# Software-pipelining the router's logit path and moment/normalise loops, issuing attention row normalisation one step earlier, and clearing out unused names

A Trainium2 kernel in raw Bass, reviewed for correctness before it was run.

## The reference

~~~python
import numpy as np
import jax
import jax.numpy as jnp
def _softmax(x, axis=-1):
    return jax.nn.softmax(x, axis=axis)
def _gelu(x):
    return jax.nn.gelu(x, approximate=True)
def _silu(x):
    return jax.nn.silu(x)
def _sigmoid(x):
    return jax.nn.sigmoid(x)
def _layernorm(x, axis=-1, eps=1e-05):
    m = jnp.mean(x, axis=axis, keepdims=True)
    v = jnp.var(x, axis=axis, keepdims=True)
    return (x - m) / jnp.sqrt(v + eps)
def _scatter_add(tgt, idx, src, axis=0):
    return tgt.at[idx].add(src)
def _segment_sum(src, seg, n):
    return jax.ops.segment_sum(src, seg, n)
kernel_name = 'mk_vit_tower_cls_d1_tok_img2048_r4_5ffa75'
def setup_inputs(seed: int=0):
    np.random.seed(seed)
    _w = jnp.asarray
    def _rec_inputs():
        import jax
        import jax.numpy as jnp
        _rk = jax.random.key(seed)
        x = -0.00340659 + 1.00146 * jax.random.normal(jax.random.fold_in(_rk, 1), (8, 256, 64, 2), jnp.float32)
        cls_tok = 0.02 * jax.random.normal(jax.random.fold_in(_rk, 5), (1, 1, 512), jnp.float32)
        return (x, cls_tok)
    x, cls_tok = _rec_inputs()
    def _L0_tok_setup():
        import jax, jax.numpy as jnp
        import numpy as np
        CH, H, N, N_SSM, SEQ_L = (1, 256, 64, 256, 512)
        def _kernel(C_ri, log_dt, B_ri, inv_A_real, A_imag, L):
            C = C_ri[..., 0] + 1j * C_ri[..., 1]
            B = B_ri[..., 0] + 1j * B_ri[..., 1]
            A = -jnp.exp(inv_A_real) + 1j * A_imag
            rep = log_dt.shape[0] // inv_A_real.shape[0]
            B = jnp.tile(B, (rep, 1))
            A = jnp.tile(A, (rep, 1))
            dt = jnp.exp(log_dt)
            dtA = A * dt[:, None]
            Ct = B[None] * C / (1.0 - dtA / 2) * dt[:, None]
            dA = (1.0 + dtA / 2) / (1.0 - dtA / 2)
            dA_log = jnp.log(dA)
            l = jnp.arange(L, dtype=jnp.float32)
            V = jnp.exp(dA_log[:, :, None] * l)
            K = 2.0 * jnp.einsum('chn,hnl->chl', Ct, V).real
            return K
        key = jax.random.key(seed)
        ks = jax.random.split(key, 5)
        return {'C_ri': jax.random.normal(ks[0], (CH, H, N, 2), dtype=jnp.float32), 'log_dt': jax.random.normal(ks[1], (H,), dtype=jnp.float32), 'B_ri': jax.random.normal(ks[2], (N_SSM, N, 2), dtype=jnp.float32), 'inv_A_real': jax.random.normal(ks[3], (N_SSM, N), dtype=jnp.float32), 'A_imag': jax.random.normal(ks[4], (N_SSM, N), dtype=jnp.float32), 'L': SEQ_L}
    _L0_tok_all = _L0_tok_setup()
    _L0_tok_in = {k: v for k, v in _L0_tok_all.items() if k in ('log_dt', 'B_ri', 'inv_A_real', 'A_imag')}
    del _L0_tok_all
    def _L0_attn_setup():
        import jax, jax.numpy as jnp
        import numpy as np
        NUM_HEADS = 16
        key = jax.random.key(seed)
        k0, k1, k2 = jax.random.split(key, 3)
        B, S, D = (2, 512, 512)
        hd = D // NUM_HEADS
        hidden_states = jax.random.normal(k0, (B, S, D), dtype=jnp.float32)
        c_attn_w = jax.random.normal(k1, (D + 2 * hd, D), dtype=jnp.float32) * 0.02
        c_attn_b = jnp.zeros((D + 2 * hd,), dtype=jnp.float32)
        c_proj_w = jax.random.normal(k2, (D, D), dtype=jnp.float32) * 0.02
        c_proj_b = jnp.zeros((D,), dtype=jnp.float32)
        return {'hidden_states': hidden_states, 'c_attn_w': c_attn_w, 'c_attn_b': c_attn_b, 'c_proj_w': c_proj_w, 'c_proj_b': c_proj_b}
    _L0_attn_all = _L0_attn_setup()
    _L0_attn_in = {k: v for k, v in _L0_attn_all.items() if k in ('c_attn_w', 'c_attn_b', 'c_proj_w', 'c_proj_b')}
    del _L0_attn_all
    def _L0_ffn_setup():
        import jax, jax.numpy as jnp
        import numpy as np
        B, S, D = (2, 512, 512)
        I = 256
        E = 32
        K = 4
        NS = 1
        ALPHA = 7.0
        def _clamped_swiglu(x, wg, wu, wd):
            g = jnp.clip(x @ wg.T, -ALPHA, ALPHA)
            u = jnp.clip(x @ wu.T, -ALPHA, ALPHA)
            return jax.nn.silu(g) * u @ wd.T
        key = jax.random.key(seed)
        ks = jax.random.split(key, 9)
        s = 0.02
        return {'hidden': jax.random.normal(ks[0], (B, S, D), jnp.float32), 'router_w': jax.random.normal(ks[1], (E, D), jnp.float32) * s, 'expert_bias': jax.random.normal(ks[2], (E,), jnp.float32) * s, 'gate_w': jax.random.normal(ks[3], (E, I, D), jnp.float32) * s, 'up_w': jax.random.normal(ks[4], (E, I, D), jnp.float32) * s, 'down_w': jax.random.normal(ks[5], (E, D, I), jnp.float32) * s, 'shared_gate_w': jax.random.normal(ks[6], (NS * I, D), jnp.float32) * s, 'shared_up_w': jax.random.normal(ks[7], (NS * I, D), jnp.float32) * s, 'shared_down_w': jax.random.normal(ks[8], (D, NS * I), jnp.float32) * s}
    _L0_ffn_all = _L0_ffn_setup()
    _L0_ffn_in = {k: v for k, v in _L0_ffn_all.items() if k in ('router_w', 'expert_bias', 'gate_w', 'up_w', 'down_w', 'shared_gate_w', 'shared_up_w', 'shared_down_w')}
    del _L0_ffn_all
    return {'x': x, 'cls_tok': cls_tok, 'L0_tok_log_dt': _L0_tok_in['log_dt'], 'L0_tok_B_ri': _L0_tok_in['B_ri'], 'L0_tok_inv_A_real': _L0_tok_in['inv_A_real'], 'L0_tok_A_imag': _L0_tok_in['A_imag'], 'L0_attn_c_attn_w': _L0_attn_in['c_attn_w'], 'L0_attn_c_attn_b': _L0_attn_in['c_attn_b'], 'L0_attn_c_proj_w': _L0_attn_in['c_proj_w'], 'L0_attn_c_proj_b': _L0_attn_in['c_proj_b'], 'L0_ffn_router_w': _L0_ffn_in['router_w'], 'L0_ffn_expert_bias': _L0_ffn_in['expert_bias'], 'L0_ffn_gate_w': _L0_ffn_in['gate_w'], 'L0_ffn_up_w': _L0_ffn_in['up_w'], 'L0_ffn_down_w': _L0_ffn_in['down_w'], 'L0_ffn_shared_gate_w': _L0_ffn_in['shared_gate_w'], 'L0_ffn_shared_up_w': _L0_ffn_in['shared_up_w'], 'L0_ffn_shared_down_w': _L0_ffn_in['shared_down_w']}
def reference(x, cls_tok, L0_tok_log_dt, L0_tok_B_ri, L0_tok_inv_A_real, L0_tok_A_imag, L0_attn_c_attn_w, L0_attn_c_attn_b, L0_attn_c_proj_w, L0_attn_c_proj_b, L0_ffn_router_w, L0_ffn_expert_bias, L0_ffn_gate_w, L0_ffn_up_w, L0_ffn_down_w, L0_ffn_shared_gate_w, L0_ffn_shared_up_w, L0_ffn_shared_down_w):
    import jax
    import jax.numpy as jnp
    def _L0_tok_ref(C_ri, log_dt, B_ri, inv_A_real, A_imag, L):
        import jax, jax.numpy as jnp
        import numpy as np
        CH, H, N, N_SSM, SEQ_L = (1, 256, 64, 256, 512)
        def _kernel(C_ri, log_dt, B_ri, inv_A_real, A_imag, L):
            C = C_ri[..., 0] + 1j * C_ri[..., 1]
            B = B_ri[..., 0] + 1j * B_ri[..., 1]
            A = -jnp.exp(inv_A_real) + 1j * A_imag
            rep = log_dt.shape[0] // inv_A_real.shape[0]
            B = jnp.tile(B, (rep, 1))
            A = jnp.tile(A, (rep, 1))
            dt = jnp.exp(log_dt)
            dtA = A * dt[:, None]
            Ct = B[None] * C / (1.0 - dtA / 2) * dt[:, None]
            dA = (1.0 + dtA / 2) / (1.0 - dtA / 2)
            dA_log = jnp.log(dA)
            l = jnp.arange(L, dtype=jnp.float32)
            V = jnp.exp(dA_log[:, :, None] * l)
            K = 2.0 * jnp.einsum('chn,hnl->chl', Ct, V).real
            return K
        return _kernel(C_ri, log_dt, B_ri, inv_A_real, A_imag, L)
    def _L0_attn_ref(hidden_states, c_attn_w, c_attn_b, c_proj_w, c_proj_b):
        import jax, jax.numpy as jnp
        import numpy as np
        NUM_HEADS = 16
        B, S, D = hidden_states.shape
        H = NUM_HEADS
        hd = D // H
        scale = hd ** (-0.5)
        qkv = hidden_states @ c_attn_w.T + c_attn_b
        q = qkv[..., :D].reshape(B, S, H, hd)
        k = qkv[..., D:D + hd]
        v = qkv[..., D + hd:]
        scores = jnp.einsum('bqhd,bkd->bhqk', q, k) * scale
        causal = jnp.tril(jnp.ones((S, S), dtype=bool))
        scores = jnp.where(causal, scores, jnp.finfo(scores.dtype).min)
        attn = jax.nn.softmax(scores, axis=-1)
        ctx = jnp.einsum('bhqk,bkd->bqhd', attn, v).reshape(B, S, D)
        out = ctx @ c_proj_w.T + c_proj_b
        return out
    def _L0_ffn_ref(hidden, router_w, expert_bias, gate_w, up_w, down_w, shared_gate_w, shared_up_w, shared_down_w):
        import jax, jax.numpy as jnp
        import numpy as np
        B, S, D = (2, 512, 512)
        I = 256
        E = 32
        K = 4
        NS = 1
        ALPHA = 7.0
        def _clamped_swiglu(x, wg, wu, wd):
            g = jnp.clip(x @ wg.T, -ALPHA, ALPHA)
            u = jnp.clip(x @ wu.T, -ALPHA, ALPHA)
            return jax.nn.silu(g) * u @ wd.T
        Bb, Ss, Dd = hidden.shape
        flat = hidden.reshape(-1, Dd)
        T = flat.shape[0]
        logits = flat @ router_w.T
        scores = jnp.sqrt(jax.nn.softplus(logits))
        _, idx = jax.lax.top_k(scores + expert_bias, K)
        topv = jnp.take_along_axis(scores, idx, axis=1)
        topv = topv / (topv.sum(axis=-1, keepdims=True) + 1e-20)
        probs = jnp.zeros((T, E), flat.dtype).at[jnp.arange(T)[:, None], idx].set(topv)
        def body(acc, xs):
            wg, wu, wd, p = xs
            return (acc + p[:, None] * _clamped_swiglu(flat, wg, wu, wd), None)
        out, _ = jax.lax.scan(body, jnp.zeros_like(flat), (gate_w, up_w, down_w, probs.T))
        out = out + _clamped_swiglu(flat, shared_gate_w, shared_up_w, shared_down_w)
        return out.reshape(Bb, Ss, Dd)
    h = _L0_tok_ref(x, L0_tok_log_dt, L0_tok_B_ri, L0_tok_inv_A_real, L0_tok_A_imag, 512)
    h = jnp.concatenate([jnp.broadcast_to(cls_tok, (h.shape[0], 1, h.shape[2])), h], axis=1)
    h = h + _L0_attn_ref(_layernorm(h, axis=-1), L0_attn_c_attn_w, L0_attn_c_attn_b, L0_attn_c_proj_w, L0_attn_c_proj_b)
    h = h + _L0_ffn_ref(_layernorm(h, axis=-1), L0_ffn_router_w, L0_ffn_expert_bias, L0_ffn_gate_w, L0_ffn_up_w, L0_ffn_down_w, L0_ffn_shared_gate_w, L0_ffn_shared_up_w, L0_ffn_shared_down_w)
    return h
_drawn_inputs = setup_inputs
def setup_inputs(seed=0):
    import zlib
    import numpy as np
    out = dict(_drawn_inputs(seed))
    spreads = {'L0_attn_c_attn_b': (0.0, 0.1), 'L0_attn_c_proj_b': (0.0, 0.1)}
    factors = {'cls_tok': 4.591,
     'L0_ffn_router_w': 4.091,
     'L0_ffn_expert_bias': 8.0,
     'L0_ffn_gate_w': 3.907,
     'L0_ffn_up_w': 3.867,
     'L0_ffn_down_w': 3.874,
     'L0_ffn_shared_gate_w': 2.841,
     'L0_ffn_shared_up_w': 2.854,
     'L0_ffn_shared_down_w': 2.846}
    for name, (base, spread) in spreads.items():
        noise = np.random.default_rng([zlib.crc32(name.encode()), seed]).standard_normal(out[name].shape)
        drawn = base * np.exp(spread * noise) if base else spread * noise
        out[name] = jnp.asarray(drawn.astype(out[name].dtype))
    for name, factor in factors.items():
        out[name] = (out[name] * factor).astype(out[name].dtype)
    return out
~~~

## The kernel before

This version passed the check below.

Parts that the change does not touch are left out, as marked.

~~~python
from contextlib import ExitStack
import numpy as np
import concourse.bass as bass
from concourse import mybir
NCH = 8
SEQ = 512
DM = 512
HD = 32
EPS = 1e-5
NEXP = 32
FF = 256
ALPHA = 7.0
NT = 17
TOKENS = 128 * (NT - 1) + NCH
SLOTS = TOKENS * 4 // 128 + NEXP
NS = SLOTS + 5
WBUF = 4
UN = 4
def exponential(V, done, out, x, t, k, scale):
    ALU = mybir.AluOpType
    ROUND = 1.5 * 2.0 ** 23
    LN2_HI = 0.693359375
# ... lines 23 to 37 left out
def ssm_stage(nc, T, preload):
    f32 = mybir.dt.float32
    ALU = mybir.AluOpType
    ACT = mybir.ActivationFunctionType
    NI = 128
    IC = 16
    CHUNKS = NI // IC
    LB = 64
    LA = SEQ // LB
    AC = LA * NCH
    PW = 9
    with ExitStack() as ctx:
        sb = lambda name, shape, dt=f32: ctx.enter_context(nc.sbuf_tensor(name, shape, dt))
        sem = lambda name: ctx.enter_context(nc.semaphore(name))
# ... lines 52 to 63 left out
        kb = [sb(f"ssm_k{n}", [128, IC, LB]) for n in range(2)]
        ps = [ctx.enter_context(nc.psum_tensor(f"ssm_ps{n}", [128, IC, LB], f32)) for n in range(2)]
        in_ready = sem("ssm_in_ready")
        preloaded = sem("ssm_preloaded")
        dve_step = sem("ssm_dve_step")
        pool_step = sem("ssm_pool_step")
        v_free = [sem(f"ssm_v_free{n}") for n in range(2)]
        q_free = [sem(f"ssm_q_free{n}") for n in range(2)]
        ps_free = [sem(f"ssm_ps_free{n}") for n in range(2)]
        q_ready = sem("ssm_q_ready")
        prod_ready = sem("ssm_prod_ready")
        turn = sem("ssm_turn")
        k_ready = sem("ssm_k_ready")
        k_free = [sem(f"ssm_k_free{n}") for n in range(2)]
        k_stored = [sem(f"ssm_k_stored{n}") for n in range(2)]
        z_steps = []
        block = ctx.enter_context(nc.Block())
        @block.sync
        def _(sp):
            sp.dma_start(par[:, 1:, :], T["ssm_par"]).then_inc(in_ready, 16)
            for p in range(2):
                sp.dma_start(par[64 * p:64 * p + 64, 0, :],
                             T["log_dt"][p:p + 1, :].partition_broadcast(64)).then_inc(in_ready, 16)
            sp.dma_start(cri[:], T["c_ri"]).then_inc(in_ready, 16)
            for tile, source in preload:
                sp.dma_start(tile, source).then_inc(preloaded, 16)
            with sp.Fori(0, CHUNKS // 2) as it:
                for n in range(2):
# ... lines 92 to 94 left out
                    sp.sem_inc(k_free[n], 1)
            sp.wait_ge(preloaded, 16 * len(preload))
        @block.scalar
        def _(act):
# ... lines 99 to 101 left out
            with act.Fori(0, CHUNKS // 2) as it:
                for n in range(2):
                    act.wait_ge(prod_ready, it * 2 + n + 1)
                    act.wait_ge(k_free[n], it + 1)
                    nc.scalar.copy(kb[n][:], ps[n][:]).then_inc(k_ready, 1)
                    act.wait_ge(k_ready, it * 2 + n + 1)
                    act.sem_inc(ps_free[n], 1)
        @block.vector
        def _(dve):
            V = nc.vector
# ... lines 112 to 116 left out
            w = lambda k: wk[:, k, :]
            dve.wait_ge(in_ready, 64)
            exponential(V, done, ex[:], par[:, 0:2, :], wk[:, 0:2, :], wk[:, 2:4, :], exi[:])
            dt_, dec = ex[:, 0, :], ex[:, 1, :]
# ... lines 121 to 184 left out
        def _(pool):
            P = nc.gpsimd
# ... lines 187 to 210 left out
        def _(pe):
# ... lines 212 to 215 left out
            with pe.Fori(0, CHUNKS // 2) as it:
                for n in range(2):
                    pe.wait_ge(dve_step, it * (2 * v_chunk) + base + (n + 1) * v_chunk)
                    pe.wait_ge(pool_step, it * (2 * q_chunk) + (n + 1) * q_chunk)
                    pe.wait_ge(ps_free[n], it + 1)
                    pe.sem_inc(turn, 1)
# ... lines 222 to 231 left out
def attention_inputs(nc, ctx, T, H):
# ... lines 233 to 239 left out
    tiles = {n: ctx.enter_context(nc.sbuf_tensor("at_" + n, s, mybir.dt.float32)) for n, s in shapes.items()}
    loads = [(t[:], T[n].partition_broadcast(128) if n == "bo" else T[n]) for n, t in tiles.items()]
    return tuple(tiles.values()), loads + [(H[:, NT - 1, :], T["cls"].partition_broadcast(128))]
def attention_stage(nc, T, H, inputs):
    f32, bf16, fr = mybir.dt.float32, mybir.dt.bfloat16, mybir.dt.float32r
    ALU, ACT, AX = mybir.AluOpType, mybir.ActivationFunctionType, mybir.AxisListType
    KC = DM // 128
    NB = 4
    STEPS = 2 * NB
    ITERS = NCH // NB
    GROUPS = 4 * STEPS
    NK = 1 + 2 * 128
    CLS = 2 * NCH
    SCALE = float(HD) ** -0.5
# ... lines 254 to 264 left out
    TP = {use: k for k, use in enumerate(tp_order())}
    TP_USES = len(TP) // 2
# ... lines 267 to 274 left out
    QK = {use: k for k, use in enumerate(qk_order())}
    QK_USES = len(QK)
    with ExitStack() as ctx:
        sb = lambda name, shape, dt=f32: ctx.enter_context(nc.sbuf_tensor("at_" + name, shape, dt))
        pb = lambda name, shape, dt=f32: ctx.enter_context(nc.psum_tensor("at_" + name, shape, dt))
        sem = lambda name: ctx.enter_context(nc.semaphore("at_" + name))
# ... lines 281 to 308 left out
        rb = sb("rb", [128, 512])
        ctxT = sb("ctxT", [128, 512])
        S = [pb(f"S{m}", [128, 512]) for m in range(4)]
        tp = [pb(f"tp{k}", [128, 512]) for k in range(2)]
        qk = pb("qk", [128, 512])
        cx = pb("cx", [128, 512])
        banks = (qk, cx)
        dve_step, act_step, pool_step = sem("dve_step"), sem("act_step"), sem("pool_step")
        var_ready, rstd_ready = sem("var_ready"), sem("rstd_ready")
        xn_ready, xn_free = sem("xn_ready"), sem("xn_free")
        hb_ready = sem("hb_ready")
        tp_full = [sem(f"tp_full{k}") for k in range(2)]
        tp_free = [sem(f"tp_free{k}") for k in range(2)]
        qk_full, qk_free = sem("qk_full"), sem("qk_free")
        sc_full, max_done, exp_done = sem("sc_full"), sem("max_done"), sem("exp_done")
        pg_read, p0_done = sem("pg_read"), sem("p0_done")
        rec_ready, rb_ready = sem("rec_ready"), sem("rb_ready")
        pv_done, ctx_ready = sem("pv_done"), sem("ctx_ready")
        wh_ready, wl_ready, xh_ready = sem("wh_ready"), sem("wl_ready"), sem("xh_ready")
        high_ready, keys_ready, ch_ready, ctx_split = sem("high_ready"), sem("keys_ready"), sem("ch_ready"), sem("ctx_split")
        stats, aggr = sem("stats"), sem("aggr")
        load = [sem(f"load{k}") for k in range(4)]
        tile_ready = sem("tile_ready")
        cls_step = sem("cls_step")
        turn, dve_turn, pool_turn = sem("turn"), sem("dve_turn"), sem("pool_turn")
        def transposed(it, use):
            k = TP[use]
            return k % 2, it * TP_USES + k // 2 + 1
        with nc.Block() as block:
            @block.sync
            def _(sp):
                for t in range(2 * NCH):
# ... lines 341 to 343 left out
                    if t >= 4:
                        sp.wait_ge(load[t % 4], 16 * (t // 4))
                        sp.sem_inc(tile_ready, 1)
                    sp.dma_start(dst, src).then_inc(load[t % 4], 16)
                for n in range(4):
                    sp.wait_ge(load[n], 16 * NCH // 2)
                    sp.sem_inc(tile_ready, 1)
            @block.tensor
            def _(pe):
                pe.wait_ge(xn_ready, 1)
                for kc in range(KC):
                    last = nc.tensor.transpose(tp[0][:, kc * 128:(kc + 1) * 128], xn[:, 0, kc * 128:(kc + 1) * 128], ident[:])
# ... lines 356 to 369 left out
                with pe.Fori(0, ITERS) as it:
                    def project_in(b):
                        for p in range(2):
                            bank, uses = transposed(it, ("x", b, p))
                            pe.wait_ge(xn_ready, it * (2 * NB) + 2 * b + p + 2)
                            pe.wait_ge(tp_free[bank], uses)
                            for kc in range(KC):
# ... lines 377 to 399 left out
                    def scores(n, j):
                        b, p, g = n // 2, n % 2, 4 * n + j
                        for m in range(4):
                            pe.wait_ge(exp_done, it * (4 * GROUPS) + 4 * g + m + 1)
                            if p == 1 and j == 0 and m == 0:
                                pe.wait_ge(keys_ready, it * (2 * NB) + 2 * b + 2)
                            pe.sem_inc(turn, 1)
                            keys = 129 if p == 0 else NK
# ... lines 408 to 416 left out
                    def transpose_probs(g):
                        n, j = divmod(g, 4)
                        pe.wait_ge(exp_done, it * (4 * GROUPS) + 4 * g + 8)
                        for kc in range(1 + n % 2):
                            bank, uses = transposed(it, ("p", g, kc))
# ... lines 422 to 428 left out
                    def context(n):
                        b, p = n // 2, n % 2
                        bank, uses = transposed(it, ("r", n, 0))
                        pe.wait_ge(rec_ready, it * STEPS + n + 1)
                        pe.wait_ge(p0_done, it * GROUPS + 4 * n + 6)
                        pe.wait_ge(tp_free[bank], uses)
                        pe.sem_inc(turn, 1)
# ... lines 436 to 481 left out
            def _(act):
                A = nc.scalar
                A.copy(wh[:], watt[:]).then_inc(wh_ready, 1)
                A.copy(oh[:], wo[:]).then_inc(wh_ready, 1)
                act.wait_ge(cls_step, 1)
                A.copy(xT[:], tp[0][:].rearrange("p (k t) -> p k t", k=KC)).then_inc(act_step, 1)
                act.wait_ge(cls_step, 2)
                act.wait_ge(pool_step, 2)
                act.wait_ge(dve_step, 1)
                for b in range(2):
                    for j in range(4):
                        rows = slice(32 * j, 32 * j + 32)
                        A.activation(kz[rows, b, j, 0:1], qk[rows, 0:1], ACT.Identity, bias=bias[rows, 4:5])
                A.activation(kT[:, 0, 0:1], qk[:, 0:1], ACT.Identity, bias=bias[:, 4:5])
                A.activation(kT[:, 1, 0:1], qk[:, 0:1], ACT.Identity, bias=bias[:, 4:5]).then_inc(act_step, 1)
                A.activation(v0[:], qk[:, 128:256], ACT.Identity, bias=bias[:, 5:6]).then_inc(act_step, 1)
                act.wait_ge(dve_step, 4)
                act.sem_inc(tp_free[0], 1)
                act.sem_inc(exp_done, 4)
                with act.Fori(0, ITERS) as it:
                    def evacuate(use, dst, view, *waits):
                        bank, uses = transposed(it, use)
                        if bank == 0:
                            act.wait_ge(tp_full[0], uses)
                            A.copy(dst, view(tp[0])).then_inc(tp_free[0], 1)
                    def project_in(b):
                        for p in range(2):
                            bank, uses = transposed(it, ("x", b, p))
                            act.wait_ge(tp_full[bank], uses)
                            A.copy(xh[:, :, 128 * p:128 * p + 128],
                                   tp[bank][:].rearrange("p (k t) -> p k t", k=KC)).then_inc(xh_ready, 1)
                        for m in range(6):
# ... lines 514 to 524 left out
                            else:
                                dst = kT[:, b % 2, 1:NK] if m == 4 else vT[:]
                                A.activation(dst, src, ACT.Identity, bias=bias[:, m:m + 1]).then_inc(qk_free, 1)
                        evacuate(("v", b, 0), vtok[:, b % 2], lambda t: t[:, 0:256].rearrange("p (k d) -> p k d", k=2)[:, :, 0:HD])
                    def probs(n, j):
                        g = 4 * n + j
                        act.wait_ge(pg_read, it * GROUPS + g + 1)
                        act.wait_ge(p0_done, it * GROUPS + g + 1)
                        for m in range(4):
                            keys = 129 if n % 2 == 0 else NK
                            act.wait_ge(max_done, it * (4 * GROUPS) + 4 * g + m + 1)
                            if m == 0 and j == 0:
                                act.wait_ge(pv_done, it * STEPS + n + 1)
# ... lines 538 to 545 left out
                    def context(n):
                        evacuate(("r", n, 0), rp[:, n % 2, :], lambda t: t[:, 0:128])
                        act.wait_ge(qk_full, it * QK_USES + QK[("rb", n, 0)] + 1)
                        act.wait_ge(ctx_ready, it * STEPS + n + 1)
                        A.copy(rb[:], qk[:]).then_inc(qk_free, 1)
                    def split_context(n):
                        act.wait_ge(ctx_ready, it * STEPS + n + 2)
                        A.copy(ch[:], ctxT[:]).then_inc(ch_ready, 1)
                    for n in range(STEPS):
                        if n % 2 == 0:
# ... lines 556 to 568 left out
            def _(dve):
                V = nc.vector
# ... lines 571 to 575 left out
                V.memset(power[:], -0.5).then_inc(dve_step, 1)
                def moments(tiles, count):
                    for q, h in enumerate(tiles):
                        V.bn_stats(st6[:, q, :], h).then_inc(stats, 1)
# ... lines 580 to 584 left out
                    dve.sem_inc(dve_turn, 1)
                    V.tensor_scalar(ve[:, 0:len(tiles)], mv[:, 0:len(tiles), 1], 1.0, EPS, ALU.mult, ALU.add).then_inc(var_ready, 1)
                def normalize(q, h):
                    V.tensor_scalar(xn[:, q, :], h, mv[:, q, 0:1], rstd[:, q:q + 1], ALU.subtract, ALU.mult).then_inc(xn_ready, 1)
                moments([H[:, CLS, :]], 1)
                dve.wait_ge(rstd_ready, 1)
# ... lines 591 to 604 left out
                with dve.Fori(0, ITERS) as it:
                    def evacuate(use, dst, view):
                        bank, uses = transposed(it, use)
                        if bank == 1:
                            dve.wait_ge(tp_full[1], uses)
                            V.tensor_copy(dst, view(tp[1])).then_inc(tp_free[1], 1)
                    def tile(b, p):
                        return H[:, bass.ds(it * (2 * NB) + 2 * b + p, 1), :].rearrange("q o d -> q (o d)")
                    def batch_moments(b):
                        k = it * (2 * NB) + 2 * b
                        dve.wait_ge(tile_ready, k + 2)
                        dve.wait_ge(xn_ready, k + 1)
                        dve.sem_inc(dve_turn, 1)
                        moments([tile(b, 0), tile(b, 1)], k + 3)
                    def rows(b):
                        k = it * (2 * NB) + 2 * b
                        dve.wait_ge(rstd_ready, it * NB + b + 2)
                        for p in range(2):
                            if b == 0:
# ... lines 624 to 629 left out
                    def first_column(g):
                        n, j = divmod(g, 4)
                        if j == 0:
                            dve.wait_ge(pv_done, it * STEPS + n + 1)
                        dve.wait_ge(exp_done, it * (4 * GROUPS) + 4 * g + 8)
                        dve.sem_inc(dve_turn, 1)
                        V.tensor_copy(r2[:, n % 2, 32 + 4 * j:36 + 4 * j],
                                      pg[:, g % 2, :, 0:1].rearrange("q m o -> q (m o)")).then_inc(p0_done, 1)
                    def project_in(b):
                        for p in range(2):
                            bank, uses = transposed(it, ("x", b, p))
                            dve.wait_ge(xh_ready, it * (2 * NB) + 2 * b + p + 1)
                            part = xh[:, :, 128 * p:128 * p + 128]
                            V.tensor_tensor(xl[:, :, 128 * p:128 * p + 128],
# ... lines 644 to 646 left out
                    def maxima(n, j):
                        g = 4 * n + j
                        for m in range(4):
                            keys = 129 if n % 2 == 0 else NK
                            dve.wait_ge(sc_full, it * (4 * GROUPS) + 4 * g + m + 1)
                            dve.wait_ge(exp_done, it * (4 * GROUPS) + 4 * g + m + 1)
                            V.tensor_reduce(out=nmax[:, m:m + 1], in_=S[m][:, 0:keys], axis=AX.X, op=ALU.max,
                                            negate=True).then_inc(max_done, 1)
# ... lines 655 to 660 left out
                    def reciprocals(n):
                        dve.wait_ge(exp_done, it * (4 * GROUPS) + 16 * n + 16 + 4)
                        V.reciprocal(r2[:, n % 2, 0:16], r2[:, n % 2, 0:16]).then_inc(rec_ready, 1)
                    def context(n):
                        evacuate(("r", n, 0), rp[:, n % 2, :], lambda t: t[:, 0:128])
# ... lines 666 to 680 left out
                    for n in range(STEPS):
                        if n % 2 == 0:
                            project_in(n // 2)
                        for j in range(4):
# ... lines 685 to 687 left out
                            if 4 * n + j > 0:
                                first_column(4 * n + j - 1)
                                take_probs(4 * n + j - 1)
                            if j == 0 and n > 0:
                                reciprocals(n - 1)
                            if j == 1 and n > 0:
                                context(n - 1)
                            if j == 2 and n > 0:
                                split_context(n - 1)
                            if j == 2 and n % 2 == 1 and n // 2 + 1 < NB:
                                rows(n // 2 + 1)
                            if j == 3 and n > 0:
                                project_out(n - 1)
                    first_column(GROUPS - 1)
                    take_probs(GROUPS - 1)
                    reciprocals(STEPS - 1)
                    context(STEPS - 1)
                    split_context(STEPS - 1)
                    project_out(STEPS - 1)
            @block.gpsimd
            def _(pool):
                P = nc.gpsimd
                def inverse_root(tiles, count):
                    pool.wait_ge(var_ready, count)
                    P.tensor_tensor(rstd[:, 0:tiles], ve[:, 0:tiles], power[:].to_broadcast([128, tiles]),
                                    ALU.pow).then_inc(rstd_ready, 1)
                P.tensor_scalar(bias[:, 0:4], bias[:, 0:4], SCALE, None, ALU.mult).then_inc(pool_step, 2)
                pool.wait_ge(dve_step, 1)
                inverse_root(1, 1)
# ... lines 717 to 722 left out
                with pool.Fori(0, ITERS) as it:
                    def rows(b):
                        for p in range(2):
                            k = it * (2 * NB) + 2 * b + p
                            pool.wait_ge(xn_ready, k + 2)
                            pool.sem_inc(pool_turn, 1)
                            h = H[:, bass.ds(k, 1), :].rearrange("q o d -> q (o d)")
                            P.tensor_tensor(h, h, bo[:], ALU.add).then_inc(hb_ready, 1)
                    def split_keys(b):
# ... lines 732 to 734 left out
                        P.tensor_copy(kp[:, 0], kT[:, b % 2]).then_inc(high_ready, 1)
                        pool.wait_ge(high_ready, it * (3 * NB) + 3 * b + 2)
                        pool.sem_inc(pool_turn, 1)
                        P.tensor_tensor(ql[:, b % 2], qT[:, b % 2, :, 128:256], qh[:, b % 2].bitcast(f32), ALU.subtract)
                        P.tensor_tensor(kp[:, 1], kT[:, b % 2], kp[:, 0].bitcast(f32), ALU.subtract).then_inc(high_ready, 1)
                        pool.wait_ge(high_ready, it * (3 * NB) + 3 * b + 3)
                        pool.sem_inc(pool_turn, 1)
                        for part, k_ in enumerate((kh, kl)):
                            P.tensor_tensor(k_[:, b % 2], kp[:, part].bitcast(f32).unsqueeze(1).to_broadcast([128, 4, NK + 1]),
                                            quad[:].unsqueeze(2).to_broadcast([128, 4, NK + 1]), ALU.mult).then_inc(keys_ready, 1)
                        pool.wait_ge(keys_ready, it * (2 * NB) + 2 * b + 2)
                    for b in range(NB):
                        inverse_root(2, it * NB + b + 2)
                        rows(b)
                        split_keys(b)
def route_stage(nc, T, H, slot_info, slot_rows):
    f32, bf16, i32, u32 = mybir.dt.float32, mybir.dt.bfloat16, mybir.dt.int32, mybir.dt.uint32
    ALU, ACT, AX = mybir.AluOpType, mybir.ActivationFunctionType, mybir.AxisListType
    KC = DM // 128
    FC = FF // 128
    CLS = NT - 1
    GROUPS = [list(range(t, min(t + 4, NT))) for t in range(0, NT, 4)]
    STATS = [range(t, min(t + 6, NT)) for t in range(0, NT, 6)]
    SB = 6
    TERMS = 8
    NE = NEXP
    with ExitStack() as ctx:
        sb = lambda name, shape, dt=f32: ctx.enter_context(nc.sbuf_tensor("rt_" + name, shape, dt))
        sem = lambda name: ctx.enter_context(nc.semaphore("rt_" + name))
# ... lines 764 to 784 left out
        L = sb("L", [128, NT, NE])
        w = [sb(f"w{k}", [128, NT, NE]) for k in range(4)]
        score = sb("score", [128, NT, NE])
        top = sb("top", [128, NT, 8])
        topi = sb("topi", [128, NT, 8], u32)
        topf = sb("topf", [128, NT, 8])
        pick = sb("pick", [128, NT, 4, NE], bf16)
        mask = sb("mask", [128, NT, NE], bf16)
        tsum = sb("tsum", [128, NT, 1])
        cnt = sb("cnt", [128, 6, NE])
        cnti = sb("cnti", [128, NE], i32)
        prod = sb("prod", [128, 4, NE])
        pos = sb("pos", [128, NT, 4])
        posi = sb("posi", [128, 3, NT * 4], i32)
        posf = sb("posf", [128, 2, NT, 4])
        rowsel = sb("rowsel", [128, SB, 4, 128], bf16)
        slotsel = sb("slotsel", [128, SB, 4, 2, NS], bf16)
        eqs = sb("eqs", [128, 4, NS])
        info = sb("info", [128, 3, NE])
        infoc = sb("infoc", [128, 2])
        infor = sb("infor", [1, 5, 128])
# ... lines 806 to 809 left out
        uc = sb("uc", [128, FC, 512])
        actT = [sb(f"actT{n}", [128, FC, 512]) for n in range(2)]
        bank = [ctx.enter_context(nc.psum_tensor(f"rt_p{k}", [128, 512], f32)) for k in range(8)]
        tx, lg, lt = bank[0:2], bank[2], bank[3]
        gu = bank[0:4]
        rank = bank[6:8]
        yb = bank[4:6]
        tab, rowp = bank[6], bank[7]
        in_ready, w_ready, zero_done, x2_done, acc_done = (sem(n) for n in ("in_ready", "w_ready", "zero_done", "x2_done", "acc_done"))
        dve_step, pool_step = sem("dve_step"), sem("pool_step")
        var_ready, rstd_ready, xn_ready = sem("var_ready"), sem("rstd_ready"), sem("xn_ready")
        tx_full, tx_taken = sem("tx_full"), sem("tx_taken")
        lg_full, lg_taken, lt_full, lt_taken = sem("lg_full"), sem("lg_taken"), sem("lt_full"), sem("lt_taken")
        sp_ready, root_ready = sem("sp_ready"), sem("root_ready")
        probs_ready, mask_ready, rank_full = sem("probs_ready"), sem("mask_ready"), sem("rank_full")
        pos_ready, rowsel_ready, slotsel_ready, table_used = sem("pos_ready"), sem("rowsel_ready"), sem("slotsel_ready"), sem("table_used")
        gu_full, gu_taken, gate_ready, silu_ready, act_ready = (sem(n) for n in ("gu_full", "gu_taken", "gate_ready", "silu_ready", "act_ready"))
        y_full, y_taken, down_done = sem("y_full"), sem("y_taken"), sem("down_done")
        info_ready, row_full, rank_read = sem("info_ready"), sem("row_full"), sem("rank_read")
        with nc.Block() as block:
            @block.sync
            def _(sp):
                for dst, name in ((ident[:], "ident"), (upf[:], "upper"), (iota[:], "iota"), (rowid[:], "rowid"), (isrow[:], "isrow")):
                    sp.dma_start(dst, T[name]).then_inc(in_ready, 16)
                sp.dma_start(rw[:], T["router"]).then_inc(in_ready, 16)
                sp.dma_start(eb[:], T["ebias"].partition_broadcast(128)).then_inc(in_ready, 16)
                sp.dma_start(sgu[:], T["sgu"]).then_inc(w_ready, 16)
                sp.dma_start(sdn[:], T["sdn"]).then_inc(w_ready, 16)
# ... lines 838 to 846 left out
                    sp.wait_ge(y_taken, t + 1)
                    sp.dma_start(T["acc"][128 * t:128 * t + n, :], H[0:n, t, :]).then_inc(acc_done, 16)
                sp.wait_ge(zero_done, 32)
                sp.wait_ge(x2_done, 16 * NT)
                sp.wait_ge(acc_done, 16 * NT)
            @block.tensor
            def _(pe):
                M = nc.tensor.matmul
                pe.wait_ge(in_ready, 7 * 16)
                for q, tiles in enumerate(GROUPS):
                    for t in tiles:
                        pe.wait_ge(xn_ready, t + 1)
                        if t >= 2:
                            pe.wait_ge(tx_taken, t - 1)
                        for kc in range(KC):
                            last = nc.tensor.transpose(tx[t % 2][:, 128 * kc:128 * kc + 128],
                                                       xa[:, t, 128 * kc:128 * kc + 128], ident[:])
                        last.then_inc(tx_full, 1)
                    n = 128 * len(tiles)
                    pe.wait_ge(tx_taken, tiles[-1] + 1)
                    if q:
                        pe.wait_ge(lg_taken, q)
                    for kc in range(KC):
                        last = M(lg[0:NE, 0:n], rw[:, kc, :], xT[:, kc, 128 * tiles[0]:128 * tiles[0] + n],
                                 start=(kc == 0), stop=(kc == KC - 1))
                    last.then_inc(lg_full, 1)
                    pe.wait_ge(lg_taken, q + 1)
                    if q:
                        pe.wait_ge(lt_taken, q)
                    for k in range(len(tiles)):
                        last = nc.tensor.transpose(lt[:, NE * k:NE * k + NE], lT[:, 128 * k:128 * k + 128], ident[0:NE, 0:NE])
                    last.then_inc(lt_full, 1)
                pe.wait_ge(lt_taken, len(GROUPS))
                pe.wait_ge(w_ready, 32)
                def gate_up(q):
                    tiles = GROUPS[q]
                    n = 128 * len(tiles)
                    if q:
                        pe.wait_ge(gu_taken, q)
                    for m in range(2 * FC):
                        for kc in range(KC):
                            last = M(gu[m][:, 0:n], sgu[:, kc, 128 * m:128 * m + 128],
                                     xT[:, kc, 128 * tiles[0]:128 * tiles[0] + n], start=(kc == 0), stop=(kc == KC - 1))
                    last.then_inc(gu_full, 1)
                def down(q):
                    pe.wait_ge(act_ready, q + 1)
                    for k, t in enumerate(GROUPS[q]):
# ... lines 894 to 898 left out
                        last.then_inc(y_full, 1)
                    pe.wait_ge(y_full, GROUPS[q][-1] + 1)
                    pe.sem_inc(down_done, 1)
                def table(tiles):
                    for t in tiles:
                        pe.wait_ge(rowsel_ready, t + 1)
# ... lines 905 to 935 left out
                table(range(2 * SB, NT))
                pe.wait_ge(info_ready, 1)
                for k in range(2):
                    last = M(rowp[0:1, 128 * k:128 * k + 128], infoc[:, k:k + 1], ident[:], start=(k == 0), stop=True,
                             skip_group_check=True)
                last.then_inc(row_full, 1)
            @block.scalar
            def _(act):
                A = nc.scalar
                for q, tiles in enumerate(GROUPS):
                    for t in tiles:
                        act.wait_ge(tx_full, t + 1)
                        A.copy(xT[:, :, 128 * t:128 * t + 128], tx[t % 2][:].rearrange("p (k t) -> p k t", k=KC)).then_inc(tx_taken, 1)
                    act.wait_ge(lg_full, q + 1)
                    if q:
                        act.wait_ge(lt_full, q)
                    A.copy(lT[:, 0:128 * len(tiles)], lg[0:NE, 0:128 * len(tiles)]).then_inc(lg_taken, 1)
                    act.wait_ge(lt_full, q + 1)
                    A.copy(L[:, tiles[0]:tiles[-1] + 1, :].rearrange("p t e -> p (t e)"), lt[:, 0:NE * len(tiles)]).then_inc(lt_taken, 1)
                for q, tiles in enumerate(GROUPS):
                    n = 128 * len(tiles)
                    act.wait_ge(gate_ready, q + 1)
                    A.activation(sil[:, :, 0:n], gc[:, :, 0:n], ACT.Silu).then_inc(silu_ready, 1)
                    if q == 0:
                        act.wait_ge(sp_ready, 1)
                        A.activation(score[:].rearrange("p t e -> p (t e)"), w[2][:].rearrange("p t e -> p (t e)"),
                                     ACT.Sqrt).then_inc(root_ready, 1)
            @block.vector
            def _(dve):
                V = nc.vector
                steps = [0]
                def done(ins):
                    steps[0] += 1
                    ins.then_inc(dve_step, 1)
                    dve.wait_ge(dve_step, steps[0])
                def flat(t):
                    return t[:].rearrange("p t e -> p (t e)")
                V.memset(slot_info[:], 0)
                done(V.memset(zero[:], 0.0))
                V.memset(mhalf[:], -0.5)
                done(V.memset(onesb[:], 1.0))
                for part in STATS:
                    for t in part:
                        V.bn_stats(st6[:, t, :], H[:, t, :]).then_inc(dve_step, 1)
                    steps[0] += len(part)
                    dve.wait_ge(dve_step, steps[0])
                    for t in part:
                        V.bn_aggr(mv[:, t, :], st6[:, t, :]).then_inc(dve_step, 1)
                    steps[0] += len(part)
                    dve.wait_ge(dve_step, steps[0])
                    V.tensor_scalar(ve[:, part[0]:part[-1] + 1], mv[:, part[0]:part[-1] + 1, 1], 1.0, EPS,
                                    ALU.mult, ALU.add).then_inc(var_ready, 1)
                for k, part in enumerate(STATS):
                    dve.wait_ge(rstd_ready, k + 1)
                    for t in part:
                        V.tensor_scalar(xa[:, t, 0:DM], H[:, t, :], mv[:, t, 0:1], rstd[:, t:t + 1],
                                        ALU.subtract, ALU.mult).then_inc(xn_ready, 1)
                dve.wait_ge(in_ready, 7 * 16)
                V.tensor_copy(upper[:], upf[:])
                def clipped(q):
                    n = 128 * len(GROUPS[q])
                    dve.wait_ge(gu_full, q + 1)
                    if q:
                        dve.wait_ge(silu_ready, q)
                    for c in range(FC):
                        last = V.tensor_scalar(gc[:, c, 0:n], gu[c][:, 0:n], -ALPHA, ALPHA, ALU.max, ALU.min)
                    last.then_inc(gate_ready, 1)
                    for c in range(FC):
# ... lines 1004 to 1010 left out
                def add_shared(q, half):
                    for t in GROUPS[q][2 * half:2 * half + 2]:
                        dve.wait_ge(y_full, t + 1)
                        V.tensor_tensor(H[:, t, :], H[:, t, :], yb[t % 2][:], ALU.add).then_inc(y_taken, 1)
                def select_slots(tiles):
                    for t in tiles:
                        if t >= SB:
# ... lines 1018 to 1022 left out
                        dve.wait_ge(slotsel_ready, t + 1)
                dve.wait_ge(lt_taken, len(GROUPS))
                e, s, s2, p = (flat(x) for x in w)
                scale = flat(w[2]).bitcast(i32)
# ... lines 1027 to 1153 left out
            def _(pool):
                P = nc.gpsimd
# ... lines 1156 to 1167 left out
def expert_stage(nc, T, slot_info, slot_rows):
    f32, i32 = mybir.dt.float32, mybir.dt.uint32
    ALU, ACT = mybir.AluOpType, mybir.ActivationFunctionType
    KC = DM // 128
    FC = FF // 128
    ITERS = SLOTS // UN
    WCOLS = KC * 2 * FF + FC * DM
    assert UN == WBUF and SLOTS % UN == 0
    with ExitStack() as ctx:
        sb = lambda name, shape, dt=f32: ctx.enter_context(nc.sbuf_tensor("ex_" + name, shape, dt))
        sem = lambda name: ctx.enter_context(nc.semaphore("ex_" + name))
# ... lines 1179 to 1191 left out
        pb = lambda name: ctx.enter_context(nc.psum_tensor("ex_" + name, [128, 512], f32))
# ... lines 1193 to 1205 left out
        W_SEED, TX_SEED, GU_SEED, TA_SEED, Y_SEED, SENT_SEED = 4, 2, 1, 1, 2, 2
# ... lines 1207 to 1210 left out
        with nc.Block() as block:
# ... lines 1212 to 1234 left out
            def _(pe):
                M = nc.tensor.matmul
# ... lines 1237 to 1286 left out
            def _(act):
                A = nc.scalar
# ... lines 1289 to 1304 left out
            def _(dve):
                V = nc.vector
# ... lines 1307 to 1325 left out
            def _(pool):
                P = nc.gpsimd
# ... lines 1328 to 1370 left out
def output_stage(nc, T):
    with nc.semaphore("out_done") as out_done, nc.Block() as block:
# ... lines 1373 to 1378 left out
def build(nc, T):
    f32, u32, i32 = mybir.dt.float32, mybir.dt.uint32, mybir.dt.int32
    T["hs"] = nc.dram_tensor("ssm_rows", (128, 128, 64), f32).ap()
    T["x2"] = nc.dram_tensor("x2_rows", (TOKENS + 128, DM + NEXP), f32).ap()
    T["acc"] = nc.dram_tensor("acc_rows", (TOKENS + 128, DM), f32).ap()
    with ExitStack() as ctx:
        slot_info = ctx.enter_context(nc.sbuf_tensor("slot_info", [1, 4 * 128], i32))
        slot_rows = ctx.enter_context(nc.sbuf_tensor("slot_rows", [128, NS], u32))
        with nc.sbuf_tensor("H", [128, NT, DM], f32) as H:
# ... lines 1388 to 1394 left out
def laid_out(x, cls_tok, L0_tok_log_dt, L0_tok_B_ri, L0_tok_inv_A_real, L0_tok_A_imag, L0_attn_c_attn_w, L0_attn_c_attn_b,
# ... lines 1396 to 1410 left out
    return {
# ... lines 1412 to 1415 left out
        "battn": np.concatenate([b[:DM].reshape(4, 128).T, np.tile(b[k], 4)[:, None], np.tile(b[v], 4)[:, None]], axis=1),
# ... lines 1417 to 1434 left out
def kernel(**inputs):
# ... lines 1436 to 1439 left out
    T = {n[3:-5]: nc.dram_tensor(n, a.shape, mybir.dt.from_np(a.dtype), kind="ExternalInput").ap() for n, a in arrays.items()}
    T["out"] = nc.dram_tensor("out_dram", (NCH, 1 + 256, DM), mybir.dt.float32, kind="ExternalOutput").ap()
# ... lines 1442 to 1445 left out
~~~

## The change

The change overlaps work that the router stage ran in sequence. TensorE transposes the rows of group q, then handles the logit transpose of group q-2 and the logits of group q-1. ScalarE follows the same skew, and VectorE computes the moments of the next part before it normalises the current one. In attention, the next batch is normalised at j == 1 instead of j == 2 so that its transposes can start sooner. Semaphores, a tile and a parameter that are no longer used are dropped.

~~~diff
--- before.py
+++ after.py
@@ -69,9 +69,8 @@
         pool_step = sem("ssm_pool_step")
         v_free = [sem(f"ssm_v_free{n}") for n in range(2)]
         q_free = [sem(f"ssm_q_free{n}") for n in range(2)]
         ps_free = [sem(f"ssm_ps_free{n}") for n in range(2)]
-        q_ready = sem("ssm_q_ready")
         prod_ready = sem("ssm_prod_ready")
         turn = sem("ssm_turn")
         k_ready = sem("ssm_k_ready")
         k_free = [sem(f"ssm_k_free{n}") for n in range(2)]
@@ -314,16 +313,16 @@
         cx = pb("cx", [128, 512])
         banks = (qk, cx)
         dve_step, act_step, pool_step = sem("dve_step"), sem("act_step"), sem("pool_step")
         var_ready, rstd_ready = sem("var_ready"), sem("rstd_ready")
-        xn_ready, xn_free = sem("xn_ready"), sem("xn_free")
+        xn_ready = sem("xn_ready")
         hb_ready = sem("hb_ready")
         tp_full = [sem(f"tp_full{k}") for k in range(2)]
         tp_free = [sem(f"tp_free{k}") for k in range(2)]
         qk_full, qk_free = sem("qk_full"), sem("qk_free")
         sc_full, max_done, exp_done = sem("sc_full"), sem("max_done"), sem("exp_done")
         pg_read, p0_done = sem("pg_read"), sem("p0_done")
-        rec_ready, rb_ready = sem("rec_ready"), sem("rb_ready")
+        rec_ready = sem("rec_ready")
         pv_done, ctx_ready = sem("pv_done"), sem("ctx_ready")
         wh_ready, wl_ready, xh_ready = sem("wh_ready"), sem("wl_ready"), sem("xh_ready")
         high_ready, keys_ready, ch_ready, ctx_split = sem("high_ready"), sem("keys_ready"), sem("ch_ready"), sem("ctx_split")
         stats, aggr = sem("stats"), sem("aggr")
@@ -498,9 +497,9 @@
                 act.wait_ge(dve_step, 4)
                 act.sem_inc(tp_free[0], 1)
                 act.sem_inc(exp_done, 4)
                 with act.Fori(0, ITERS) as it:
-                    def evacuate(use, dst, view, *waits):
+                    def evacuate(use, dst, view):
                         bank, uses = transposed(it, use)
                         if bank == 0:
                             act.wait_ge(tp_full[0], uses)
                             A.copy(dst, view(tp[0])).then_inc(tp_free[0], 1)
@@ -693,9 +692,9 @@
                             if j == 1 and n > 0:
                                 context(n - 1)
                             if j == 2 and n > 0:
                                 split_context(n - 1)
-                            if j == 2 and n % 2 == 1 and n // 2 + 1 < NB:
+                            if j == 1 and n % 2 == 1 and n // 2 + 1 < NB:
                                 rows(n // 2 + 1)
                             if j == 3 and n > 0:
                                 project_out(n - 1)
                     first_column(GROUPS - 1)
@@ -792,9 +791,8 @@
         mask = sb("mask", [128, NT, NE], bf16)
         tsum = sb("tsum", [128, NT, 1])
         cnt = sb("cnt", [128, 6, NE])
         cnti = sb("cnti", [128, NE], i32)
-        prod = sb("prod", [128, 4, NE])
         pos = sb("pos", [128, NT, 4])
         posi = sb("posi", [128, 3, NT * 4], i32)
         posf = sb("posf", [128, 2, NT, 4])
         rowsel = sb("rowsel", [128, SB, 4, 128], bf16)
@@ -815,9 +813,9 @@
         rank = bank[6:8]
         yb = bank[4:6]
         tab, rowp = bank[6], bank[7]
         in_ready, w_ready, zero_done, x2_done, acc_done = (sem(n) for n in ("in_ready", "w_ready", "zero_done", "x2_done", "acc_done"))
-        dve_step, pool_step = sem("dve_step"), sem("pool_step")
+        dve_step = sem("dve_step")
         var_ready, rstd_ready, xn_ready = sem("var_ready"), sem("rstd_ready"), sem("xn_ready")
         tx_full, tx_taken = sem("tx_full"), sem("tx_taken")
         lg_full, lg_taken, lt_full, lt_taken = sem("lg_full"), sem("lg_taken"), sem("lt_full"), sem("lt_taken")
         sp_ready, root_ready = sem("sp_ready"), sem("root_ready")
@@ -852,31 +850,41 @@
             @block.tensor
             def _(pe):
                 M = nc.tensor.matmul
                 pe.wait_ge(in_ready, 7 * 16)
-                for q, tiles in enumerate(GROUPS):
-                    for t in tiles:
+                def transpose_rows(q):
+                    for t in GROUPS[q]:
                         pe.wait_ge(xn_ready, t + 1)
                         if t >= 2:
                             pe.wait_ge(tx_taken, t - 1)
                         for kc in range(KC):
                             last = nc.tensor.transpose(tx[t % 2][:, 128 * kc:128 * kc + 128],
                                                        xa[:, t, 128 * kc:128 * kc + 128], ident[:])
                         last.then_inc(tx_full, 1)
+                def logits(q):
+                    tiles = GROUPS[q]
                     n = 128 * len(tiles)
                     pe.wait_ge(tx_taken, tiles[-1] + 1)
                     if q:
                         pe.wait_ge(lg_taken, q)
                     for kc in range(KC):
                         last = M(lg[0:NE, 0:n], rw[:, kc, :], xT[:, kc, 128 * tiles[0]:128 * tiles[0] + n],
                                  start=(kc == 0), stop=(kc == KC - 1))
                     last.then_inc(lg_full, 1)
+                def transpose_logits(q):
                     pe.wait_ge(lg_taken, q + 1)
                     if q:
                         pe.wait_ge(lt_taken, q)
-                    for k in range(len(tiles)):
+                    for k in range(len(GROUPS[q])):
                         last = nc.tensor.transpose(lt[:, NE * k:NE * k + NE], lT[:, 128 * k:128 * k + 128], ident[0:NE, 0:NE])
                     last.then_inc(lt_full, 1)
+                for q in range(len(GROUPS) + 2):
+                    if q < len(GROUPS):
+                        transpose_rows(q)
+                    if q >= 2:
+                        transpose_logits(q - 2)
+                    if 1 <= q <= len(GROUPS):
+                        logits(q - 1)
                 pe.wait_ge(lt_taken, len(GROUPS))
                 pe.wait_ge(w_ready, 32)
                 def gate_up(q):
                     tiles = GROUPS[q]
@@ -941,18 +949,23 @@
                 last.then_inc(row_full, 1)
             @block.scalar
             def _(act):
                 A = nc.scalar
-                for q, tiles in enumerate(GROUPS):
-                    for t in tiles:
-                        act.wait_ge(tx_full, t + 1)
-                        A.copy(xT[:, :, 128 * t:128 * t + 128], tx[t % 2][:].rearrange("p (k t) -> p k t", k=KC)).then_inc(tx_taken, 1)
-                    act.wait_ge(lg_full, q + 1)
-                    if q:
-                        act.wait_ge(lt_full, q)
-                    A.copy(lT[:, 0:128 * len(tiles)], lg[0:NE, 0:128 * len(tiles)]).then_inc(lg_taken, 1)
-                    act.wait_ge(lt_full, q + 1)
-                    A.copy(L[:, tiles[0]:tiles[-1] + 1, :].rearrange("p t e -> p (t e)"), lt[:, 0:NE * len(tiles)]).then_inc(lt_taken, 1)
+                for q in range(len(GROUPS) + 2):
+                    if q < len(GROUPS):
+                        for t in GROUPS[q]:
+                            act.wait_ge(tx_full, t + 1)
+                            A.copy(xT[:, :, 128 * t:128 * t + 128],
+                                   tx[t % 2][:].rearrange("p (k t) -> p k t", k=KC)).then_inc(tx_taken, 1)
+                    if q >= 2:
+                        tiles = GROUPS[q - 2]
+                        act.wait_ge(lt_full, q - 1)
+                        A.copy(L[:, tiles[0]:tiles[-1] + 1, :].rearrange("p t e -> p (t e)"),
+                               lt[:, 0:NE * len(tiles)]).then_inc(lt_taken, 1)
+                    if 1 <= q <= len(GROUPS):
+                        n = 128 * len(GROUPS[q - 1])
+                        act.wait_ge(lg_full, q)
+                        A.copy(lT[:, 0:n], lg[0:NE, 0:n]).then_inc(lg_taken, 1)
                 for q, tiles in enumerate(GROUPS):
                     n = 128 * len(tiles)
                     act.wait_ge(gate_ready, q + 1)
                     A.activation(sil[:, :, 0:n], gc[:, :, 0:n], ACT.Silu).then_inc(silu_ready, 1)
@@ -973,9 +986,9 @@
                 V.memset(slot_info[:], 0)
                 done(V.memset(zero[:], 0.0))
                 V.memset(mhalf[:], -0.5)
                 done(V.memset(onesb[:], 1.0))
-                for part in STATS:
+                def moments(part):
                     for t in part:
                         V.bn_stats(st6[:, t, :], H[:, t, :]).then_inc(dve_step, 1)
                     steps[0] += len(part)
                     dve.wait_ge(dve_step, steps[0])
@@ -984,15 +997,18 @@
                     steps[0] += len(part)
                     dve.wait_ge(dve_step, steps[0])
                     V.tensor_scalar(ve[:, part[0]:part[-1] + 1], mv[:, part[0]:part[-1] + 1, 1], 1.0, EPS,
                                     ALU.mult, ALU.add).then_inc(var_ready, 1)
-                for k, part in enumerate(STATS):
+                def normalize(k):
                     dve.wait_ge(rstd_ready, k + 1)
-                    for t in part:
+                    for t in STATS[k]:
                         V.tensor_scalar(xa[:, t, 0:DM], H[:, t, :], mv[:, t, 0:1], rstd[:, t:t + 1],
                                         ALU.subtract, ALU.mult).then_inc(xn_ready, 1)
-                dve.wait_ge(in_ready, 7 * 16)
-                V.tensor_copy(upper[:], upf[:])
+                for k in range(len(STATS) + 1):
+                    if k < len(STATS):
+                        moments(STATS[k])
+                    if k >= 1:
+                        normalize(k - 1)
                 def clipped(q):
                     n = 128 * len(GROUPS[q])
                     dve.wait_ge(gu_full, q + 1)
                     if q:
~~~

## The check

The check is the build for the chip, then a run in the instruction-level simulator with its race detector on. The run must end, and the outputs must be finite and agree with the reference within bounds. The ways it can end:

A. it passes
B. a data race: two accesses to the same memory (SBUF, PSUM or DRAM) that nothing orders, a PSUM bank conflict among them
C. a semaphore race: a wait that different increments can meet, or an increment or clear that is not ordered with a wait and can change what the wait sees
D. deadlock or hang: instructions wait on each other for ever, whether the build finds the cycle, the simulator stops, or the run times out
E. NaN or inf turns up in an output or on the way
F. wrong values: finite, but they differ from the reference by more than the check allows
G. a read of memory that was never written or still holds another tile's data, or an access out of bounds
H. the build refuses the kernel: no space, an operand or instruction that the hardware rules do not allow, or a check of the builder such as low-precision accumulation
I. the chip stops the program with an error

## The review, before the run

**Router PE/ACT skew.** There are five groups. PE runs rows(0); rows(1), logits(0); rows(2), tl(0), logits(1); and so on, ending with tl(3), logits(4); tl(4). ACT runs the matching order.
- `lg` (one bank): `logits(q)` waits `lg_taken >= q`. ACT's q-th `lT` copy, in its step q, supplies that count after `lg_full >= q`. Safe.
- `lT` (one buffer): the old `lt_full` guard before the copy is gone. The copy of group q-1 now follows the `L` copy of group q-2, which waited `lt_full, q - 1`. PE has therefore finished reading the previous `lT`. Safe.
- `lt`: `transpose_logits(q)` waits `lg_taken, q + 1` and `lt_taken, q`. For q = 4 it needs 5 and 4, and ACT's step 5 gives both (`L` of group 3, then `lT` of group 4). No cycle.
- `tx`: `tx_taken >= t - 1` still guards the two banks. `gate_up` reuses banks 0 to 3 only after `lt_taken` reaches 5. Safe.

**DVE moments/normalise.** The order is m0, m1, n0, m2, n1, n2. `normalize` adds nothing to `dve_step`, so the counts in `steps[0]` still agree. GpSimd serves `var_ready` in the same part order. `ve`, `mv`, `rstd` and `xa` slices are disjoint per part. Nothing here waits on PE. Safe.

**Attention `rows` at j == 1.** `rows(b)` waits `rstd_ready, it * NB + b + 2`, which needs `batch_moments(b)` earlier in DVE's stream. That call must sit in the three hidden lines ahead of `first_column`. It deadlocks only if the call is at j == 2. GpSimd is free by then: odd-n scores need `keys_ready`, so the previous `split_keys` has finished. The old `xn` has been transposed, because DVE's `project_in` waited on `xh_ready`.

**Dropped names.** `q_ready`, `xn_free`, `rb_ready`, `prod` and the router's `pool_step` have no visible user. A hidden user would be a `NameError`.

**The removed DVE wait.** `dve.wait_ge(in_ready, 7 * 16)` is gone. PE still waits for all seven loads, and the chain PE → `tx_full`/`lt_full` → ACT → `lt_taken` → DVE orders the constants before DVE's later uses. The Trainium skill's "DMA: Bandwidth & Descriptors" says only the full count means the data has landed, and 112 is the full count here. Safe for those later uses.

**Least trusted place: `upper`.** The same hunk also deletes `V.tensor_copy(upper[:], upf[:])`. None of the added lines puts it back: the replacement loop holds only `moments` and `normalize`. No hunk touches GpSimd or the later DVE code.
- SP still loads `upf` through `(upf[:], "upper")`, and `in_ready` still counts seven loads. Nothing visible now converts the matrix.
- `upper`'s declaration is unchanged, although this change removes other dead names such as `prod`. That suggests `upper` still has a reader.
- The reader is almost certainly the hidden rank matmul. `mask` is bf16, `onesb` is filled as a bf16 companion, and `rank_full` reports prefix counts. A triangular matrix is the natural stationary operand there.
- That matmul would then read a tile with no writer. SBUF here is released and reused stage by stage, so the bytes are either NaN fill or leftovers from an earlier stage.
- Ranks feed `pos`, then the slot selectors, the row table and the expert scatter, so a bad read cannot stay harmless.

`mask_ready` orders PE after DVE, so no race is reported; the operand simply lacks contents. The simulator should object at the read. If it lets stale finite bytes through, the symptom moves to wrong values or NaN. The version passes only if a hidden line already fills `upper` or nothing reads it.

Chances: A 8%, B 2%, C 1%, D 4%, E 9%, F 9%, G 65%, H 1%, I 1%.

Forecast: G.

## The result

The version read memory that it had not written, or went out of bounds.

~~~text
RuntimeError: Attempt to read data for sbuf tensor rt_upper (id: 71) accessed memory that's potentially conflicting with
  - at_watt (line 239, 
~~~

## The repair

A later version passed the same check. Against the failing version:

~~~diff
--- before.py
+++ after.py
@@ -1002,18 +1002,20 @@
                     dve.wait_ge(rstd_ready, k + 1)
                     for t in STATS[k]:
                         V.tensor_scalar(xa[:, t, 0:DM], H[:, t, :], mv[:, t, 0:1], rstd[:, t:t + 1],
                                         ALU.subtract, ALU.mult).then_inc(xn_ready, 1)
                 for k in range(len(STATS) + 1):
                     if k < len(STATS):
                         moments(STATS[k])
                     if k >= 1:
                         normalize(k - 1)
+                dve.wait_ge(in_ready, 7 * 16)
+                V.tensor_copy(upper[:], upf[:])
                 def clipped(q):
                     n = 128 * len(GROUPS[q])
                     dve.wait_ge(gu_full, q + 1)
                     if q:
                         dve.wait_ge(silu_ready, q)
                     for c in range(FC):
                         last = V.tensor_scalar(gc[:, c, 0:n], gu[c][:, 0:n], -ALPHA, ALPHA, ALU.max, ALU.min)
                     last.then_inc(gate_ready, 1)
                     for c in range(FC):
~~~

## Why

The fault is a deletion inside the hunk that reorders VectorE's layer-norm work. Two lines followed the old loops:

`dve.wait_ge(in_ready, 7 * 16)`
`V.tensor_copy(upper[:], upf[:])`

The new code puts `def moments(part)`, `def normalize(k)` and a driving loop in their place. The driving loop calls only those two functions, and the next statement is `def clipped(q)`. No added line anywhere in the change writes `upper`.

SyncE still loads the source matrix, through the pair `(upf[:], "upper")`. That fills `upf`. The copy that filled `upper` from it no longer exists.

The order of events follows from how the stages share SBUF. The router stage takes its tensors inside its own `ExitStack`. `attention_inputs` takes its tiles on a `ctx` that its caller passes; where that `ctx` closes is left out, but the tool message fits a release before the router stage allocates. The tool message says that a read for `rt_upper` touched memory that conflicts with `at_watt`. So at least part of `rt_upper` lies on bytes that `at_watt` used before. The `line 239` in the message fits the line `tiles = {n: ctx.enter_context(nc.sbuf_tensor("at_" + n, ...` of `attention_inputs`. It follows the omitted lines 233 to 239, so it is line 240 before the change, and the removed `q_ready` line above it moves it up by one.

With the copy present, the first access to `rt_upper` is a write, and the bytes become its own. With the copy gone, the first access is a read of bytes that still belong to an attention tensor, and the simulator refuses it.

The repair puts the two lines back after the new loop and shows no other difference.
- The `tensor_copy` removes the fault. It gives `upper` its contents before any reader, so it cures the cause and does not merely quiet the check.
- The `wait_ge` orders the copy after the load. Without it, nothing earlier in VectorE's stream, as printed, would order the read of `upf` after SyncE's load; GpSimd's code, which serves `rstd_ready`, is left out.

The other parts of the change are still in the version that passed. The skewed TensorE and ScalarE loops, the interleaved `moments` and `normalize`, the earlier `rows(n // 2 + 1)` in attention and the dropped names therefore have nothing to do with the failure.

Three things stay open. The message is cut off after `at_watt`, so other overlapping tensors may follow. The instruction that read `upper` is in omitted lines; a rank matmul on TensorE is the likely reader, but it is not shown. Restoring the copy without the wait, or the wait without the copy, was not run.

## On a chip

Yes, there would be harm, by the code: `upper` would hold whatever earlier tensors left there, part of it from `at_watt`'s space, and its reader would compute with those bytes, probably giving wrong ranks and slots without an error. This rests on the missing write and the overlap named in the message; no chip run is shown, and the use for ranks is inferred because the reader is left out.

## The review in hindsight

The review was right in both letter and cause. The deciding step was to read the removed lines of the VectorE hunk one by one and look for each among the added lines: "None of the added lines puts it back: the replacement loop holds only `moments` and `normalize`." It then used a good cross-check: the change removes dead names such as `prod` but keeps `upper`'s declaration, so `upper` probably still has a reader.

It also expected leftovers from an earlier stage, which is what the message names with `at_watt`.

One real weakness is that several statements rest on omitted code. The reader as a rank matmul is presented as "almost certainly" so, which is fair. "`mask_ready` orders PE after DVE, so no race is reported" is stated flatly, although neither the increment nor the wait on `mask_ready` is printed. The forecast did not need it. The reasoning that cleared the skewed loops agrees with the later pass, which kept them.

## What to carry to other kernels

When straight-line code is regrouped into functions and a driving loop, match every removed statement to an added one; one-off set-up lines standing between two loops are easily lost. For each tensor whose declaration survives, find its first write and check that it is ordered before the first read. A load into a staging tensor such as `upf` does not fill the tensor that consumers use. Where stages reuse SBUF, a lost first write leaves another stage's bytes in place, as the overlap with `at_watt` showed here.
